# A change to a kernel

A Trainium2 kernel in raw Bass. Each change is traced through the code before it is run; then its result is given, and at the end why.

## The inputs

From the reference program:

~~~python
kernel_name = 'mk_hybrid_d1_jaxref_r8_a91dd8'
~~~

The reference program's inputs, by name, type and shape:

~~~text
L0_attn_a_hidden_states: float32 [8, 512, 128]
L0_attn_a_W_q: float32 [128, 128]
L0_attn_b_ln1_g: float32 [128]
L0_attn_b_ln1_b: float32 [128]
L0_attn_b_ln2_g: float32 [128]
L0_attn_b_ln2_b: float32 [128]
L0_attn_b_time_decay: float32 [128]
L0_attn_b_time_first: float32 [128]
L0_attn_b_time_mix_k: float32 [128]
L0_attn_b_time_mix_v: float32 [128]
L0_attn_b_time_mix_r: float32 [128]
L0_attn_b_att_Wk: float32 [128, 128]
L0_attn_b_att_Wv: float32 [128, 128]
L0_attn_b_att_Wr: float32 [128, 128]
L0_attn_b_att_Wo: float32 [128, 128]
L0_attn_b_cm_k: float32 [128]
L0_attn_b_cm_r: float32 [128]
L0_attn_b_ffn_Wk: float32 [512, 128]
L0_attn_b_ffn_Wr: float32 [128, 128]
L0_attn_b_ffn_Wv: float32 [128, 512]
L0_ffn_router_w: float32 [8, 128]
L0_ffn_router_b: float32 [8]
L0_ffn_w1: float32 [8, 128, 512]
L0_ffn_b1: float32 [8, 512]
L0_ffn_w2: float32 [8, 512, 128]
L0_ffn_b2: float32 [8, 128]
L0_ffn_gamma: float32 [128]
L0_ffn_beta: float32 [128]
~~~

## The kernel

This version passes the check below. Parts that the changes do not touch are left out, as marked.

~~~python
from contextlib import ExitStack
import concourse.bass as bass
from concourse import mybir
from concourse.alu_op_type import AluOpType as ALU
F32 = mybir.dt.float32
ACT = mybir.ActivationFunctionType
P = 128
EPS = 1e-5
MIN_LOG = -1e38
STAGES = 4
QUIET_UNTIL = 2
WARM_UP = 16
DMA = 16
VECTORS = ["ln1_g", "ln1_b", "ln2_g", "ln2_b", "decay", "first", "mix_k", "mix_v", "mix_r", "cm_k", "cm_r", "b2"]
class At:
    def __init__(self, values, offset, active=True, quiet=False):
        self.values, self.offset, self.active, self.quiet = values, offset, active, quiet
        self.done, self.before = values[1][offset + 1], values[1][offset]
        self.looped = not isinstance(self.before, int)
        self.later = self.looped or self.before > 0
        self.first = not self.later
    def count(self, more=0, each=1):
        return self.values[each][self.offset + more]
    def freed(self, users):
        return users[:1] if self.looped else [(s, n) for s, n in users if n > 0]
def step(program):
    def run(b, *args, **more):
        if b.active:
            program(b, *args, **more)
    return run
def hybrid_layer(nc, hidden, w_q, w1, w2, b1, wk, wv, wr, wo, f_wk, f_wr, f_wv, vectors, gamma, beta, out):
    B, T, C = hidden.shape
    J = T // P
    H = w1.shape[1] // P
    assert C == P and f_wk.shape[1] == H * P
    with ExitStack() as ctx:
        def sb(name, shape):
            return ctx.enter_context(nc.sbuf_tensor(name, shape, F32))
        def sem(name):
            return ctx.enter_context(nc.semaphore(name))
        def rows(name):
            return sb(name, [P, J, P])
        def cols(name):
            return sb(name, [P, T])
# ... lines 45 to 51 left out
        VEC = sb("VEC", [P, len(VECTORS)])
        GAMMA = sb("GAMMA", [P, C])
        BETA = sb("BETA", [P, J, C])
        IDENT = sb("IDENT", [P, P])
        ONE = sb("ONE", [P, 1])
        WDEC = sb("WDEC", [P, 1])
        WEXP = sb("WEXP", [P, 1])
        WROW = sb("WROW", [P, T])
        MEAN = sb("MEAN", [P, P])
# ... lines 61 to 63 left out
        K_EPS, K_NEG, K_RSQRT = (sb(n, [P, 2 * J]) for n in ("K_EPS", "K_NEG", "K_RSQRT"))
        def vec(name):
            n = VECTORS.index(name)
            return VEC[:, n:n + 1]
        banks = [ctx.enter_context(nc.psum_tensor(f"bank{n}", [P, T], F32)) for n in range(8)]
# ... lines 69 to 81 left out
        class Norm:
            def __init__(self, n, kind="plain"):
                self.stats = sb(n + "_stats", [P, J, 6])
                self.mv = sb(n + "_mv", [P, J, 2])
                self.ve = sb(n + "_ve", [P, 2 * J])
                self.tmp = sb(n + "_tmp", [P, J])
                self.carry = sb(n + "_carry", [P, 1])
                self.nm = sb(n + "_nm", [P, J])
                self.rs = sb(n + "_rs", [P, 2 * J])
                self.nb = sb(n + "_nb", [P, J])
                self.back = sb(n + "_back", [P, J])
                self.stats_done = sem(n + "_stats_done")
                self.mv_ready = sem(n + "_mv_ready")
                self.ve_ready = sem(n + "_ve_ready")
                self.rs_ready = sem(n + "_rs_ready")
                if kind != "scale only":
                    self.nb_ready = sem(n + "_nb_ready")
                if kind == "twice":
                    self.tmp_ready = sem(n + "_tmp_ready")
                    self.q_ready = sem(n + "_q_ready")
        class Ffn:
            def __init__(self, n, x, x_ready, y_out, out_used, banks):
                self.bank_T, self.bank_h, self.bank_z = banks["T"], banks["h"], banks["z"]
                self.z_rows = self.bank_z[:].rearrange("p (j c) -> p j c", j=J)
                self.x, self.x_ready = x, x_ready
                self.norm, self.znorm = Norm(n + "_y"), Norm(n + "_z", "scale only")
                self.xb, self.xb_ready = rows(n + "_xb"), sem(n + "_xb_ready")
                self.y, self.y_ready = rows(n + "_y"), sem(n + "_y_ready")
                self.yT_psum = sem(n + "_yT_psum")
                self.yTb, self.yTb_ready = cols(n + "_yTb"), sem(n + "_yTb_ready")
                self.h = sb(n + "_h", [P, H, T])
                self.h_psum = [sem(f"{n}_h{f}_psum") for f in range(H)]
                self.h_ready = [sem(f"{n}_h{f}_ready") for f in range(H)]
                self.z_psum = sem(n + "_z_psum")
                self.zg, self.zg_ready = rows(n + "_zg"), sem(n + "_zg_ready")
                self.out, self.out_ready = y_out, sem(n + "_out_ready")
                self.out_used = out_used
        X0, x0_loaded = rows("X0"), sem("x0_loaded")
        na = Norm("attn")
        XN, xn_ready = rows("XN"), sem("xn_ready")
        xnT_psum, xnT_ready = sem("xnT_psum"), sem("xnT_ready")
        XNT = cols("XNT")
        GRAM, gram_psum, gram_ready = sb("GRAM", [P, C]), sem("gram_psum"), sem("gram_ready")
        PROJ, proj_psum, proj_ready = sb("PROJ", [P, C]), sem("proj_psum"), sem("proj_ready")
        attn_psum = sem("attn_psum")
        X1, x1_ready = rows("X1"), sem("x1_ready")
        X2, X3, X4 = rows("X2"), rows("X3"), rows("X4")
        x2_kept = sem("x2_kept")
        stored = sem("stored")
        nt = Norm("tmix", "twice")
        X2K = rows("X2K")
        back_half, back_ready = sem("back_half"), sem("back_ready")
        N, n_ready = rows("N"), sem("n_ready")
        nT_psum = sem("nT_psum")
        XA, xa_ready = sb("XA", [P, T + 1]), sem("xa_ready")
# ... lines 137 to 159 left out
        o_psum = sem("o_psum")
        U1, u1_ready = rows("U1"), sem("u1_ready")
        X2U, x2u_ready = rows("X2U"), sem("x2u_ready")
        ncm = Norm("cmix")
        NC, nc_ready = rows("NC"), sem("nc_ready")
        ncT_psum = sem("ncT_psum")
        XC, xc_ready = sb("XC", [P, T + 1]), sem("xc_ready")
# ... lines 167 to 169 left out
        kk_psum = [sem(f"kk{f}_psum") for f in range(H)]
        KR, kr_ready = sb("KR", [P, H, T]), [sem(f"kr{f}_ready") for f in range(H)]
        KK, kk_ready = sb("KK", [P, H, T]), [sem(f"kk{f}_ready") for f in range(H)]
        kv_psum, r2_psum = sem("kv_psum"), sem("r2_psum")
# ... lines 174 to 180 left out
        f1 = Ffn("f1", X1, x1_ready, X2, [(x2_kept, DMA), (n_ready, 1)], f1_banks)
        f2 = Ffn("f2", X3, x3_ready, X4, [(stored, DMA)], f2_banks)
        x2_ready, x4_ready = f1.out_ready, f2.out_ready
        def each_iteration(engines, body, after_first=None, dma_counts=()):
            first, last = STAGES, B
# ... lines 186 to 189 left out
            def numbers(i):
                return {each: {k: max(0, min(i + k, B)) * each for k in span} for each in (1, DMA)}
# ... lines 192 to 196 left out
                def held(value, name):
                    register = engines.alloc_register(name)
                    engines.reg_mov(register, value)
                    return engines.snap(register)
# ... lines 201 to 211 left out
            def load_x0(b):
                if b.later:
                    sp.wait_ge(x1_ready, b.before)
                sp.dma_start(X0[:], of(x0_dram, b)).then_inc(x0_loaded, DMA)
            @step
            def keep_x2(b):
                sp.wait_ge(x2_ready, b.done)
                if b.later:
                    sp.wait_ge(x2u_ready, b.before)
                sp.dma_start(X2K[:], X2[:]).then_inc(x2_kept, DMA)
            @step
            def store(b):
                sp.wait_ge(x4_ready, b.done)
                sp.dma_start(of(out_dram, b), X4[:]).then_inc(stored, DMA)
            def of(dram, b):
                return dram[bass.ds(b.count() * T, T), :].rearrange("(j p) c -> p j c", p=P)
            def iteration(s0, s1, s2, s3):
                load_x0(s0)
                keep_x2(s2)
                store(s3)
# ... lines 232 to 247 left out
        def _(pool):
            pool.memset(K_EPS[:], EPS).then_inc(const_ready, 1)
            pool.memset(K_NEG[:], -1.0).then_inc(const_ready, 1)
            pool.memset(K_RSQRT[:], -0.5).then_inc(const_ready, 1)
            pool.memset(ONE[:], 1.0).then_inc(const_ready, 1)
            pool.memset(MEAN[:], 1.0 / C).then_inc(const_ready, 1)
# ... lines 254 to 261 left out
            @step
            def scale(b, n, users, with_bias=True):
                pool.wait_ge(n.mv_ready, b.done)
                for s in users:
                    if b.later:
                        pool.wait_ge(s, b.before)
                pool.tensor_tensor(n.ve[:, 0:J], n.mv[:, :, 1], K_EPS[:, 0:J], ALU.add).then_inc(n.ve_ready, 1)
                if with_bias:
                    pool.tensor_tensor(n.nm[:], n.mv[:, :, 0], K_NEG[:, 0:J], ALU.mult)
                pool.wait_ge(n.ve_ready, b.done)
                pool.tensor_tensor(n.rs[:, 0:J], n.ve[:, 0:J], K_RSQRT[:, 0:J], ALU.pow).then_inc(n.rs_ready, 1)
                if with_bias:
                    pool.wait_ge(n.rs_ready, b.done)
                    pool.tensor_tensor(n.nb[:], n.nm[:], n.rs[:, 0:J], ALU.mult).then_inc(n.nb_ready, 1)
            @step
            def scale_twice(b, n):
                pool.wait_ge(n.mv_ready, b.done)
                if b.later:
                    pool.wait_ge(back_ready, b.before)
                if b.later:
                    pool.wait_ge(n_ready, b.before)
                pool.tensor_tensor(n.ve[:, J:], n.mv[:, :, 1], K_EPS[:, 0:J], ALU.add).then_inc(n.ve_ready, 1)
                pool.tensor_tensor(n.nm[:], n.mv[:, :, 0], K_NEG[:, 0:J], ALU.mult)
                pool.wait_ge(n.ve_ready, b.done)
                pool.tensor_tensor(n.tmp[:], n.ve[:, J:], K_EPS[:, 0:J], ALU.mult).then_inc(n.tmp_ready, 1)
                pool.wait_ge(n.tmp_ready, b.done)
                pool.tensor_tensor(n.ve[:, 0:J], n.mv[:, :, 1], n.tmp[:], ALU.add).then_inc(n.q_ready, 1)
                pool.wait_ge(n.q_ready, b.done)
                pool.tensor_tensor(n.rs[:], n.ve[:], K_RSQRT[:], ALU.pow).then_inc(n.rs_ready, 1)
                pool.wait_ge(n.rs_ready, b.done)
                pool.tensor_tensor(n.nb[:], n.nm[:], n.rs[:, 0:J], ALU.mult).then_inc(n.nb_ready, 1)
            @step
            def back_scale(b, n):
                pool.wait_ge(n.rs_ready, b.done)
                if b.later:
                    pool.wait_ge(u1_ready, b.before)
                pool.tensor_tensor(n.tmp[:], n.ve[:, 0:J], n.rs[:, 0:J], ALU.mult).then_inc(back_half, 1)
                pool.wait_ge(back_half, b.done)
                pool.tensor_tensor(n.back[:], n.tmp[:], n.rs[:, J:], ALU.mult).then_inc(back_ready, 1)
            def iteration(s0, s1, s2, s3):
                scale(s0, na, [xn_ready])
                scale(s1, f1.znorm, [f1.out_ready], with_bias=False)
                scale(s2, ncm, [nc_ready])
                scale_twice(s1, nt)
                scale(s3, f2.znorm, [f2.out_ready], with_bias=False)
                back_scale(s1, nt)
                scale(s0, f1.norm, [f1.y_ready])
                scale(s2, f2.norm, [f2.y_ready])
            each_iteration(pool, iteration)
        @block.vector
        def _(dve):
            v = nc.vector
            @step
            def stats(b, n, src, src_ready, each=1):
                dve.wait_ge(src_ready, b.count(1, each))
                if b.later:
                    dve.wait_ge(n.mv_ready, b.before)
                for j in range(J):
                    last = v.bn_stats(n.stats[:, j, :], src[:, j, :])
                last.then_inc(n.stats_done, 1)
            @step
            def mean_var(b, n, scale_ready):
                if b.later:
                    dve.wait_ge(scale_ready, b.before)
                dve.wait_ge(n.stats_done, b.done)
                v.memset(n.carry[:], 0.0)
                for j in range(J):
                    last = v.bn_aggr(n.mv[:, j, :], n.stats[:, j, :])
                last.then_inc(n.mv_ready, 1)
            @step
            def attn_out(b):
                dve.wait_ge(attn_psum, b.done)
                if b.later:
                    dve.wait_ge(f1.y_ready, b.before)
                if b.later:
                    dve.wait_ge(f1.xb_ready, b.before)
                v.tensor_tensor(X1[:], bank_aA[:].rearrange("p (j c) -> p j c", j=J), X0[:], ALU.add).then_inc(x1_ready, 1)
            @step
            def ffn_residual(b, f):
                if b.first:
                    dve.wait_ge(loaded["ffn"], 5 * DMA)
                dve.wait_ge(f.x_ready, b.done)
                if b.later:
                    dve.wait_ge(f.out_ready, b.before)
                v.tensor_tensor(f.xb[:], f.x[:], BETA[:], ALU.add).then_inc(f.xb_ready, 1)
            @step
            def ffn_gain(b, f):
                if b.first:
                    dve.wait_ge(loaded["ffn"], 5 * DMA)
                dve.wait_ge(f.z_psum, b.done)
                if b.later:
                    dve.wait_ge(f.out_ready, b.before)
                v.tensor_tensor(f.zg[:], f.z_rows, GAMMA[:].unsqueeze(1).broadcast_to([P, J, C]), ALU.mult).then_inc(f.zg_ready, 1)
            @step
            def ffn_out(b, f):
                dve.wait_ge(f.znorm.rs_ready, b.done)
                dve.wait_ge(f.zg_ready, b.done)
                dve.wait_ge(f.xb_ready, b.done)
                for s, each in f.out_used:
                    if b.later:
                        dve.wait_ge(s, b.count(0, each))
                for j in range(J):
                    last = v.scalar_tensor_tensor(f.out[:, j, :], f.zg[:, j, :], f.znorm.rs[:, j:j + 1], f.xb[:, j, :],
                                                  ALU.mult, ALU.add)
                last.then_inc(f.out_ready, 1)
            @step
            def change(b, x, x_ready, diff, diff_ready, diff_used):
                dve.wait_ge(x_ready, b.done)
                for s in diff_used:
                    if b.later:
                        dve.wait_ge(s, b.before)
                v.tensor_tensor(diff[:], x[:, 1:], x[:, 0:T], ALU.subtract).then_inc(diff_ready, 1)
            @step
            def mix(b, x, diff, diff_ready, weight, dst, dst_ready, dst_used):
                dve.wait_ge(diff_ready, b.done)
                if b.later:
                    dve.wait_ge(dst_used, b.before)
                v.scalar_tensor_tensor(dst[:], diff[:], vec(weight), x[:, 0:T], ALU.mult, ALU.add).then_inc(dst_ready, 1)
            @step
            def running_max(b):
                dve.wait_ge(k_psum, b.done)
                if b.later:
                    dve.wait_ge(diff_ready, b.before)
                v.tensor_tensor_scan(PP[:, 1:], WROW[:], bank_k[:], MIN_LOG, ALU.add, ALU.max).then_inc(pp_ready, 1)
            @step
            def differences(b):
# ... lines 388 to 390 left out
                if b.later:
                    dve.wait_ge(high_ready, b.before)
                v.scalar_tensor_tensor(DIFF[:, 0, :], PP[:, 0:T], WDEC[:], bank_k[:], ALU.add, ALU.subtract)
                v.scalar_tensor_tensor(DIFF[:, 1, :], bank_k[:], vec("first"), PP[:, 0:T],
                                       ALU.add, ALU.subtract).then_inc(diff_ready, 1)
            @step
            def exponents_low(b):
                dve.wait_ge(diff_ready, b.done)
                if b.later:
                    dve.wait_ge(ea_ready, b.before)
                v.tensor_scalar(LOW[:], DIFF[:], 0.0, None, ALU.min).then_inc(low_ready, 1)
            @step
            def exponents_high(b):
                dve.wait_ge(diff_ready, b.done)
                if b.later:
                    dve.wait_ge(eb_ready, b.before)
                v.tensor_scalar(HIGH[:], DIFF[:], 0.0, None, ALU.max).then_inc(high_ready, 1)
            @step
            def new_values(b):
                dve.wait_ge(eb_ready, b.done)
                dve.wait_ge(v_psum, b.done)
                if b.later:
                    dve.wait_ge(ab_ready, b.before)
                v.tensor_tensor(EV[:], EB[:, 0, :], bank_v[:], ALU.mult).then_inc(ev_ready, 1)
            @step
            def first_values(b):
                dve.wait_ge(ea_ready, b.done)
                dve.wait_ge(v_psum, b.done)
                if b.later:
                    dve.wait_ge(nd_ready, b.before)
                v.tensor_tensor(EA[:, 1, :], EA[:, 2, :], bank_v[:], ALU.mult).then_inc(m2_ready, 1)
            @step
            def denominator_sum(b):
                dve.wait_ge(ea_ready, b.done)
                dve.wait_ge(eb_ready, b.done)
                if b.later:
                    dve.wait_ge(m1_ready, b.before)
                v.tensor_tensor_scan(AB[:, 1, 1:], EA[:, 0, :], EB[:, 0, :], 0.0, ALU.mult, ALU.add).then_inc(b_ready, 1)
            @step
            def numerator_sum(b):
                dve.wait_ge(ev_ready, b.done)
                dve.wait_ge(ea_ready, b.done)
                if b.later:
                    dve.wait_ge(m1_ready, b.before)
                v.tensor_tensor_scan(AB[:, 0, 1:], EA[:, 0, :], EV[:], 0.0, ALU.mult, ALU.add).then_inc(ab_ready, 1)
            @step
            def weighted(b):
                dve.wait_ge(b_ready, b.done)
                dve.wait_ge(ab_ready, b.done)
                if b.later:
                    dve.wait_ge(nd_ready, b.before)
                v.tensor_tensor(M1[:], AB[:, :, 0:T], EB[:, 1:2, :].broadcast_to([P, 2, T]), ALU.mult).then_inc(m1_ready, 1)
            @step
            def with_current(b):
# ... lines 445 to 448 left out
                if b.later:
                    dve.wait_ge(dn_ready, b.before)
                v.tensor_tensor(ND[:], M1[:], EA[:, 1:3, :], ALU.add).then_inc(nd_ready, 1)
            @step
            def gate_sum(b):
                dve.wait_ge(nd_ready, b.done)
                dve.wait_ge(er_ready, b.done)
                if b.later:
                    dve.wait_ge(ld_ready, b.before)
                v.scalar_tensor_tensor(DN[:], ER[:], 1.0, ND[:, 1, :], ALU.add, ALU.mult).then_inc(dn_ready, 1)
            @step
            def gate_log(b):
                dve.wait_ge(ld_ready, b.done)
                if b.later:
                    dve.wait_ge(rc_ready, b.before)
                v.scalar_tensor_tensor(RL[:], bank_r[:], 0.0, LD[:], ALU.min, ALU.subtract).then_inc(rl_ready, 1)
            @step
            def gated(b):
                dve.wait_ge(rc_ready, b.done)
                if b.later:
                    dve.wait_ge(o_psum, b.before)
                v.tensor_tensor(RW[:], ND[:, 0, :], RC[:], ALU.mult).then_inc(rw_ready, 1)
            @step
            def tmix_out(b):
                dve.wait_ge(o_psum, b.done)
                dve.wait_ge(back_ready, b.done)
                if b.later:
                    dve.wait_ge(nc_ready, b.before)
                if b.later:
                    dve.wait_ge(x2u_ready, b.before)
                o = bank_o[:].rearrange("p (j c) -> p j c", j=J)
                for j in range(J):
                    last = v.scalar_tensor_tensor(U1[:, j, :], N[:, j, :], nt.back[:, j:j + 1], o[:, j, :],
                                                  ALU.mult, ALU.add)
                last.then_inc(u1_ready, 1)
            @step
            def tmix_residual(b):
                dve.wait_ge(u1_ready, b.done)
                dve.wait_ge(x2_kept, b.count(1, DMA))
                if b.later:
                    dve.wait_ge(x3_ready, b.before)
                v.tensor_tensor(X2U[:], X2K[:], U1[:], ALU.add).then_inc(x2u_ready, 1)
            @step
            def cgate_log(b):
                dve.wait_ge(ld2_ready, b.done)
                if b.later:
                    dve.wait_ge(sg_ready, b.before)
                v.scalar_tensor_tensor(RL2[:], bank_r2[:], 0.0, LD2[:], ALU.min, ALU.subtract).then_inc(rl2_ready, 1)
            @step
            def cmix_gated(b):
                dve.wait_ge(sg_ready, b.done)
                dve.wait_ge(kv_psum, b.done)
                if b.later:
                    dve.wait_ge(x3_ready, b.before)
                v.tensor_tensor(KVS[:], bank_kv[:], SG[:], ALU.mult).then_inc(kvs_ready, 1)
            @step
            def cmix_out(b):
                dve.wait_ge(kvs_ready, b.done)
                dve.wait_ge(x2u_ready, b.done)
                if b.later:
                    dve.wait_ge(f2.y_ready, b.before)
                if b.later:
                    dve.wait_ge(f2.xb_ready, b.before)
                v.tensor_tensor(X3[:], KVS[:].rearrange("p (j c) -> p j c", j=J), X2U[:], ALU.add).then_inc(x3_ready, 1)
            def iteration(s0, s1, s2, s3):
                with_current(s2)
                gate_sum(s2)
                stats(s0, na, X0, x0_loaded, each=DMA)
                gate_log(s2)
                mean_var(s0, na, na.nb_ready)
                stats(s1, f1.znorm, f1.z_rows, f1.z_psum)
                gated(s2)
                ffn_gain(s1, f1)
                mean_var(s1, f1.znorm, f1.znorm.rs_ready)
                tmix_out(s2)
                stats(s2, ncm, U1, u1_ready)
                mean_var(s2, ncm, ncm.nb_ready)
                ffn_out(s1, f1)
                ffn_residual(s3, f2)
                stats(s1, nt, X2, x2_ready)
                mean_var(s1, nt, back_ready)
                attn_out(s0)
                tmix_residual(s2)
                stats(s0, f1.norm, X1, f1.x_ready)
                change(s2, XC, xc_ready, DC, dc_ready, [xk2_ready, xr2_ready])
                mix(s2, XC, DC, dc_ready, "cm_r", XR2, xr2_ready, r2_psum)
                mean_var(s0, f1.norm, f1.norm.nb_ready)
                mix(s2, XC, DC, dc_ready, "cm_k", XK2, xk2_ready, kk_psum[H - 1])
                stats(s3, f2.znorm, f2.z_rows, f2.z_psum)
                ffn_residual(s0, f1)
                ffn_gain(s3, f2)
                change(s1, XA, xa_ready, DX, dx_ready, [xk_ready, xv_ready, xr_ready])
                mean_var(s3, f2.znorm, f2.znorm.rs_ready)
                mix(s1, XA, DX, dx_ready, "mix_k", XK, xk_ready, k_psum)
                mix(s1, XA, DX, dx_ready, "mix_v", XV, xv_ready, v_psum)
                mix(s1, XA, DX, dx_ready, "mix_r", XR, xr_ready, r_psum)
                running_max(s1)
                cgate_log(s2)
                differences(s1)
                ffn_out(s3, f2)
                exponents_low(s1)
                cmix_gated(s2)
                exponents_high(s1)
                cmix_out(s2)
                stats(s2, f2.norm, X3, f2.x_ready)
                denominator_sum(s1)
                new_values(s1)
                mean_var(s2, f2.norm, f2.norm.nb_ready)
                numerator_sum(s1)
                first_values(s1)
                weighted(s1)
# ... lines 560 to 576 left out
            def decay_along_tokens():
# ... lines 578 to 581 left out
                dve.wait_ge(decay_row, 1)
                v.tensor_scalar(WROW[:], WROW[:], WDEC[:], None, ALU.add).then_inc(decay_row, 1)
                dve.wait_ge(decay_row, 2)
                centre_ffn()
            each_iteration(dve, iteration, after_first=decay_along_tokens, dma_counts=(1, -1, -3))
        @block.scalar
        def _(act):
            a = nc.scalar
            @step
            def normed(b, n, src, dst, dst_ready, dst_used):
                act.wait_ge(n.nb_ready, b.done)
                for s in dst_used:
                    if b.later:
                        act.wait_ge(s, b.before)
                for j in range(J):
                    last = a.activation(dst[:, j, :], src[:, j, :], ACT.Identity, scale=n.rs[:, j:j + 1], bias=n.nb[:, j:j + 1])
                last.then_inc(dst_ready, 1)
            @step
            def evacuate(b, src, src_ready, dst, dst_ready, dst_used):
                act.wait_ge(src_ready, b.done)
                for s in dst_used:
                    if b.later:
                        act.wait_ge(s, b.before)
                a.activation(dst, src, ACT.Copy).then_inc(dst_ready, 1)
            @step
            def evacuate_affine(b, src_ready, bank, dst, gain, shift, dst_ready, dst_used):
                act.wait_ge(src_ready, b.done)
                for s in dst_used:
                    if b.later:
                        act.wait_ge(s, b.before)
                a.activation(dst[:, 1:], bank[:], ACT.Identity, scale=vec(gain), bias=vec(shift)).then_inc(dst_ready, 1)
            @step
            def ffn_y_bias(b, f):
                act.wait_ge(f.yT_psum, b.done)
                if b.first:
                    act.wait_ge(b2_centred, 1)
                if b.later:
                    act.wait_ge(f.z_psum, b.before)
                a.activation(f.yTb[:], f.bank_T[:], ACT.Identity, bias=B2C[:]).then_inc(f.yTb_ready, 1)
            @step
            def ffn_relu(b, f, n):
                if b.first:
                    act.wait_ge(b1_ready, 1)
                act.wait_ge(f.h_psum[n], b.done)
                if b.later:
                    act.wait_ge(f.z_psum, b.before)
                a.activation(f.h[:, n, :], f.bank_h[n][:], ACT.Relu, bias=B1C[:, n:n + 1]).then_inc(f.h_ready[n], 1)
            @step
            def exp_low(b):
                act.wait_ge(low_ready, b.done)
                if b.later:
                    act.wait_ge(nd_ready, b.before)
                a.activation(EA[:, 0:3:2, :], LOW[:], ACT.Exp).then_inc(ea_ready, 1)
            @step
            def exp_high(b):
                act.wait_ge(high_ready, b.done)
                if b.later:
                    act.wait_ge(m1_ready, b.before)
                a.activation(EB[:], HIGH[:], ACT.Exp, scale=-1.0).then_inc(eb_ready, 1)
            @step
            def one(b, dst, src, func, src_ready, dst_ready, dst_used, **more):
                act.wait_ge(src_ready, b.done)
                if b.later:
                    act.wait_ge(dst_used, b.before)
                a.activation(dst[:], src[:], func, **more).then_inc(dst_ready, 1)
            @step
            def cmix_relu(b, n):
                act.wait_ge(kk_psum[n], b.done)
                if b.later:
                    act.wait_ge(kk_ready[n], b.before)
                a.activation(KR[:, n, :], bank_kk[n][:], ACT.Relu).then_inc(kr_ready[n], 1)
            @step
            def cmix_square(b, n):
                act.wait_ge(kr_ready[n], b.done)
                if b.later:
                    act.wait_ge(kv_psum, b.before)
                a.activation(KK[:, n, :], KR[:, n, :], ACT.Square).then_inc(kk_ready[n], 1)
            def iteration(s0, s1, s2, s3):
                cmix_square(s3, 2)
                cmix_square(s3, 3)
                one(s3, SG, RL2, ACT.Exp, rl2_ready, sg_ready, kvs_ready)
                normed(s1, f1.norm, X1, f1.y, f1.y_ready, [f1.yT_psum])
                exp_low(s2)
                ffn_y_bias(s1, f1)
                exp_high(s2)
                one(s2, AR, bank_r, ACT.Abs, r_psum, ar_ready, er_ready)
                ffn_relu(s1, f1, 0)
                ffn_relu(s1, f1, 1)
                one(s2, ER, AR, ACT.Exp, ar_ready, er_ready, dn_ready, scale=-1.0)
                ffn_relu(s1, f1, 2)
                normed(s3, f2.norm, X3, f2.y, f2.y_ready, [f2.yT_psum])
                ffn_relu(s1, f1, 3)
                one(s2, LD, DN, ACT.Ln, dn_ready, ld_ready, rl_ready)
                ffn_y_bias(s3, f2)
                one(s2, RC, RL, ACT.Exp, rl_ready, rc_ready, rw_ready)
                ffn_relu(s3, f2, 2)
                normed(s0, na, X0, XN, xn_ready, [xnT_psum, gram_psum])
                ffn_relu(s3, f2, 0)
                ffn_relu(s3, f2, 1)
                evacuate(s0, bank_aG[:, 0:C], gram_psum, GRAM[:], gram_ready, [proj_psum])
                evacuate(s0, bank_aT[:], xnT_psum, XNT[:], xnT_ready, [attn_psum])
                evacuate(s0, bank_aP[:, 0:C], proj_psum, PROJ[:], proj_ready, [attn_psum])
                normed(s2, ncm, U1, NC, nc_ready, [ncT_psum])
                ffn_relu(s3, f2, 3)
                evacuate_affine(s2, ncT_psum, bank_cT, XC, "ln2_g", "ln2_b", xc_ready, [xk2_ready, xr2_ready])
                normed(s1, nt, X2, N, n_ready, [nT_psum, u1_ready])
                one(s2, AR2, bank_r2, ACT.Abs, r2_psum, ar2_ready, er2_ready)
                evacuate_affine(s1, nT_psum, bank_tT, XA, "ln1_g", "ln1_b", xa_ready, [xk_ready, xv_ready, xr_ready])
                one(s2, ER2, AR2, ACT.Exp, ar2_ready, er2_ready, ld2_ready, scale=-1.0)
                cmix_relu(s2, 1)
                cmix_relu(s2, 0)
                one(s2, LD2, ER2, ACT.Ln, er2_ready, ld2_ready, rl2_ready, bias=ONE[:])
                cmix_square(s2, 0)
                cmix_relu(s2, 2)
                cmix_square(s2, 1)
                cmix_relu(s2, 3)
            a.preload_act_table_set("natural_log_exp_and_others")
            act.wait_ge(loaded["first"], 2 * DMA)
            a.activation(WEXP[:], vec("decay"), ACT.Exp).then_inc(decay_exp, 1)
            act.wait_ge(decay_exp, 1)
            a.mul(WDEC[:], WEXP[:], -1.0).then_inc(decay_ready, 1)
            act.wait_ge(const_ready, 6)
            act.wait_ge(pads_ready, 4)
            each_iteration(act, iteration)
        @block.tensor
        def _(pe):
            t_ = nc.tensor
            def warm_up(b, norm, bank):
                if b.quiet:
                    pe.wait_ge(norm.mv_ready, b.done)
                    for _ in range(WARM_UP):
                        t_.transpose(bank[:, 0:P], IDENT[:], IDENT[:])
            def transposed(src, bank, done):
                for j in range(J):
                    last = t_.transpose(bank[:, j * P:(j + 1) * P], src[:, j, :], IDENT[:])
                last.then_inc(done, 1)
            @step
            def attn_transpose(b, users):
                for s, count in b.freed(users):
                    pe.wait_ge(s, count)
                warm_up(b, na, bank_aT)
                pe.wait_ge(xn_ready, b.done)
                transposed(XN, bank_aT, xnT_psum)
            @step
            def attn_gram(b, users):
                pe.wait_ge(xn_ready, b.done)
                for s, count in b.freed(users):
                    pe.wait_ge(s, count)
                for j in range(J):
                    last = t_.matmul(bank_aG[:, 0:C], XN[:, j, :], XN[:, j, :], start=(j == 0), stop=(j == J - 1))
                last.then_inc(gram_psum, 1)
            @step
            def attn_proj(b, users):
                if b.first:
                    pe.wait_ge(loaded["first"], 2 * DMA)
                pe.wait_ge(gram_ready, b.done)
                for s, count in b.freed(users):
                    pe.wait_ge(s, count)
                t_.matmul(bank_aP[:, 0:C], Wq[:], GRAM[:], start=True, stop=True).then_inc(proj_psum, 1)
            @step
            def attn_apply(b, users):
                pe.wait_ge(proj_ready, b.done)
                pe.wait_ge(xnT_ready, b.done)
                for s, count in b.freed(users):
                    pe.wait_ge(s, count)
                for j in range(J):
                    last = t_.matmul(bank_aA[:, j * C:(j + 1) * C], XNT[:, j * P:(j + 1) * P], PROJ[:], start=True, stop=True)
                last.then_inc(attn_psum, 1)
            @step
            def ffn_transpose(b, f, users):
                for s, count in b.freed(users):
                    pe.wait_ge(s, count)
                warm_up(b, f.norm, f.bank_T)
                pe.wait_ge(f.y_ready, b.done)
                transposed(f.y, f.bank_T, f.yT_psum)
            @step
            def ffn_hidden(b, f, n, users):
                if b.first:
                    pe.wait_ge(loaded["ffn"], 5 * DMA)
                pe.wait_ge(f.yTb_ready, b.done)
                for s, count in b.freed(users):
                    pe.wait_ge(s, count)
                t_.matmul(f.bank_h[n][:], W1[:, n * P:(n + 1) * P], f.yTb[:], start=True, stop=True).then_inc(f.h_psum[n], 1)
            @step
            def ffn_start(b, f, users):
                pe.wait_ge(f.yTb_ready, b.done)
                for s, count in b.freed(users):
                    pe.wait_ge(s, count)
                for j in range(J):
                    t_.matmul(f.bank_z[:, j * C:(j + 1) * C], f.yTb[:, j * P:(j + 1) * P], IDENT[:], start=(j == 0), stop=False,
                              is_transpose=True, skip_group_check=True)
            @step
            def ffn_down(b, f, n):
                if b.first:
                    pe.wait_ge(w2_centred, 1)
                pe.wait_ge(f.h_ready[n], b.done)
                for j in range(J):
                    last = t_.matmul(f.bank_z[:, j * C:(j + 1) * C], f.h[:, n, j * P:(j + 1) * P], W2[:, n, :], start=False,
                                     stop=(n == H - 1), skip_group_check=True)
                if n == H - 1:
                    last.then_inc(f.z_psum, 1)
            @step
            def tmix_transpose(b, users):
                for s, count in b.freed(users):
                    pe.wait_ge(s, count)
                warm_up(b, nt, bank_tT)
                pe.wait_ge(n_ready, b.done)
                transposed(N, bank_tT, nT_psum)
            @step
            def tmix_product(b, x, x_ready, w, bank, done, users):
                if b.first:
                    pe.wait_ge(loaded["tmix"], 4 * DMA)
                pe.wait_ge(x_ready, b.done)
                for s, count in b.freed(users):
                    pe.wait_ge(s, count)
                t_.matmul(bank[:], w[:], x[:], start=True, stop=True).then_inc(done, 1)
            @step
            def tmix_o(b, users):
                if b.first:
                    pe.wait_ge(loaded["tmix"], 4 * DMA)
                pe.wait_ge(rw_ready, b.done)
                for s, count in b.freed(users):
                    pe.wait_ge(s, count)
                for j in range(J):
                    last = t_.matmul(bank_o[:, j * C:(j + 1) * C], RW[:, j * P:(j + 1) * P], Wo[:], start=True, stop=True)
                last.then_inc(o_psum, 1)
            @step
            def cmix_transpose(b, users):
                for s, count in b.freed(users):
                    pe.wait_ge(s, count)
                warm_up(b, ncm, bank_cT)
                pe.wait_ge(nc_ready, b.done)
                transposed(NC, bank_cT, ncT_psum)
            @step
            def cmix_up(b, n, users):
                if b.first:
                    pe.wait_ge(loaded["cmix"], 3 * DMA)
                pe.wait_ge(xk2_ready, b.done)
                for s, count in b.freed(users):
                    pe.wait_ge(s, count)
                t_.matmul(bank_kk[n][:], FWk[:, n * P:(n + 1) * P], XK2[:], start=True, stop=True).then_inc(kk_psum[n], 1)
            @step
            def cmix_down(b, n, users=()):
                if b.first:
                    pe.wait_ge(loaded["cmix"], 3 * DMA)
                pe.wait_ge(kk_ready[n], b.done)
                for s, count in b.freed(users):
                    pe.wait_ge(s, count)
                for j in range(J):
                    last = t_.matmul(bank_kv[:, j * C:(j + 1) * C], KK[:, n, j * P:(j + 1) * P], FWv[:, n, :],
                                     start=(n == 0 and j == 0), stop=(n == H - 1), skip_group_check=True)
                if n == H - 1:
                    last.then_inc(kv_psum, 1)
            @step
            def cmix_r(b, users):
                if b.first:
                    pe.wait_ge(loaded["cmix"], 3 * DMA)
                pe.wait_ge(xr2_ready, b.done)
                for s, count in b.freed(users):
                    pe.wait_ge(s, count)
                for j in range(J):
                    last = t_.matmul(bank_r2[:, j * C:(j + 1) * C], XR2[:, j * P:(j + 1) * P], FWr[:], start=True, stop=True)
                last.then_inc(r2_psum, 1)
            def iteration(s0, s1, s2, s3):
                cmix_down(s3, 1)
                cmix_down(s3, 2)
                cmix_down(s3, 3)
                tmix_product(s2, XR, xr_ready, Wr, bank_r, r_psum,
                             [(kr_ready[0], s2.before), (x1_ready, s0.before), (proj_ready, s0.before), (rl_ready, s2.before)])
                ffn_transpose(s1, f1, [(kr_ready[2], s2.before), (f1.zg_ready, s1.before), (f1.yTb_ready, s1.before)])
                tmix_product(s2, XV, xv_ready, Wv, bank_v, v_psum,
                             [(xa_ready, s1.before), (f2.h_ready[1], s3.before), (f1.h_ready[3], s1.before), (m2_ready, s2.before)])
                ffn_hidden(s1, f1, 1,
                           [(diff_ready, s1.before), (kr_ready[1], s2.before), (f2.h_ready[3], s3.before), (f2.yTb_ready, s3.before), (f1.h_ready[1], s1.before)])
                ffn_hidden(s1, f1, 0,
                           [(f2.zg_ready, s3.before), (xnT_ready, s0.before), (f2.h_ready[0], s3.before), (f1.h_ready[2], s1.before), (f1.h_ready[0], s1.before)])
                ffn_start(s1, f1, [(f1.yTb_ready, s1.done), (kr_ready[2], s2.before), (f1.zg_ready, s1.before)])
                ffn_hidden(s1, f1, 2,
                           [(f1.h_ready[0], s1.done), (f2.zg_ready, s3.before), (xnT_ready, s0.before), (f2.h_ready[0], s3.before), (f1.h_ready[2], s1.before)])
                ffn_down(s1, f1, 0)
                ffn_hidden(s1, f1, 3,
                           [(m2_ready, s2.done), (xa_ready, s1.before), (f2.h_ready[1], s3.before), (f1.h_ready[3], s1.before)])
                ffn_down(s1, f1, 1)
                ffn_transpose(s3, f2,
                              [(f1.h_ready[1], s1.done), (diff_ready, s1.before), (kr_ready[1], s2.before), (f2.h_ready[3], s3.before), (f2.yTb_ready, s3.before)])
                ffn_down(s1, f1, 2)
                ffn_down(s1, f1, 3)
                ffn_hidden(s3, f2, 0,
                           [(f1.h_ready[2], s1.done), (f1.h_ready[0], s1.done), (f2.zg_ready, s3.before), (xnT_ready, s0.before), (f2.h_ready[0], s3.before)])
                ffn_hidden(s3, f2, 2, [(rl2_ready, s2.before), (f2.h_ready[2], s3.before)])
                tmix_o(s2, [(kr_ready[3], s2.before), (xc_ready, s2.before), (u1_ready, s2.before)])
                ffn_hidden(s3, f2, 3,
                           [(f2.yTb_ready, s3.done), (f1.h_ready[1], s1.done), (diff_ready, s1.before), (kr_ready[1], s2.before), (f2.h_ready[3], s3.before)])
                ffn_hidden(s3, f2, 1,
                           [(f1.h_ready[3], s1.done), (m2_ready, s2.done), (xa_ready, s1.before), (f2.h_ready[1], s3.before)])
                attn_transpose(s0,
                               [(f2.h_ready[0], s3.done), (f1.h_ready[2], s1.done), (f1.h_ready[0], s1.done), (f2.zg_ready, s3.before), (xnT_ready, s0.before)])
                attn_gram(s0, [(kvs_ready, s2.before), (gram_ready, s0.before)])
                attn_proj(s0,
                          [(rl_ready, s2.done), (kr_ready[0], s2.before), (x1_ready, s0.before), (proj_ready, s0.before)])
                ffn_start(s3, f2,
                          [(xnT_ready, s0.done), (f2.h_ready[0], s3.done), (f1.h_ready[2], s1.done), (f1.h_ready[0], s1.done), (f2.zg_ready, s3.before)])
                attn_apply(s0,
                           [(proj_ready, s0.done), (rl_ready, s2.done), (kr_ready[0], s2.before), (x1_ready, s0.before)])
                ffn_down(s3, f2, 0)
                cmix_transpose(s2, [(u1_ready, s2.done), (kr_ready[3], s2.before), (xc_ready, s2.before)])
                ffn_down(s3, f2, 1)
                ffn_down(s3, f2, 2)
                ffn_down(s3, f2, 3)
                cmix_r(s2, [(f2.h_ready[2], s3.done), (rl2_ready, s2.before)])
                tmix_transpose(s1,
                               [(f2.h_ready[1], s3.done), (f1.h_ready[3], s1.done), (m2_ready, s2.done), (xa_ready, s1.before)])
                cmix_up(s2, 1,
                        [(f2.h_ready[3], s3.done), (f2.yTb_ready, s3.done), (f1.h_ready[1], s1.done), (diff_ready, s1.before), (kr_ready[1], s2.before)])
                cmix_up(s2, 0,
                        [(x1_ready, s0.done), (proj_ready, s0.done), (rl_ready, s2.done), (kr_ready[0], s2.before)])
                cmix_up(s2, 2, [(f1.zg_ready, s1.done), (f1.yTb_ready, s1.done), (kr_ready[2], s2.before)])
                cmix_up(s2, 3, [(xc_ready, s2.done), (u1_ready, s2.done), (kr_ready[3], s2.before)])
                tmix_product(s1, XK, xk_ready, Wk, bank_k, k_psum,
                             [(kr_ready[1], s2.done), (f2.h_ready[3], s3.done), (f2.yTb_ready, s3.done), (f1.h_ready[1], s1.done), (diff_ready, s1.before)])
                cmix_down(s2, 0, [(gram_ready, s0.done), (kvs_ready, s2.before)])
            def centre_ffn():
                pe.wait_ge(const_ready, 6)
                pe.wait_ge(loaded["first"], 2 * DMA)
                t_.matmul(banks[7][:, 0:1], MEAN[:], vec("b2"), start=True, stop=True).then_inc(b2_mean_psum, 1)
                pe.wait_ge(loaded["ffn"], 5 * DMA)
                pe.wait_ge(b2_centred, 1)
                for n in range(H):
                    last = t_.matmul(banks[7][:, 2 + n:3 + n], W1[:, n * P:(n + 1) * P], B2C[:], start=True, stop=True)
                last.then_inc(b1_part_psum, 1)
            pe.wait_ge(ident_ready, 1)
            each_iteration(pe, iteration, after_first=centre_ffn)
def kernel(**inputs):
# ... lines 915 to 921 left out
    C = hidden.shape[2]
    J = hidden.shape[1] // P
# ... lines 924 to 927 left out
    laid = {
# ... lines 929 to 933 left out
        "gamma": np.tile(ffn["gamma"], (P, 1)), "beta": np.tile(ffn["beta"], (P, J)),
    }
    nc = bacc.Bacc("TRN2", target_bir_lowering=False, num_devices=1)
    arrays, args = {}, []
    for name, a in laid.items():
        a = np.ascontiguousarray(a)
        arrays["in_" + name] = a
        args.append(nc.dram_tensor("in_" + name, a.shape, mybir.dt.from_np(a.dtype), kind="ExternalInput").ap())
    args.append(nc.dram_tensor("out_x", hidden.shape, F32, kind="ExternalOutput").ap())
# ... lines 943 to 945 left out
~~~

## The check

Each version is built for the chip and then run in the instruction-level simulator with its race detector on. The run must end, and the outputs must be finite and agree with the reference within bounds. A version can fail by a data race, a semaphore race, a deadlock, NaN or inf, wrong values, a read of memory that it has not written, or a refusal by the build. The simulator fills memory that was never written with NaN and refuses most reads of bytes that still belong to an earlier tile.

## Change 1, to the kernel above

~~~diff
--- before.py
+++ after.py
@@ -105,6 +105,7 @@
                 self.z_rows = self.bank_z[:].rearrange("p (j c) -> p j c", j=J)
                 self.x, self.x_ready = x, x_ready
                 self.norm, self.znorm = Norm(n + "_y"), Norm(n + "_z", "scale only")
+                self.sq, self.var = rows(n + "_sq"), sb(n + "_var", [P, J])
                 self.xb, self.xb_ready = rows(n + "_xb"), sem(n + "_xb_ready")
                 self.y, self.y_ready = rows(n + "_y"), sem(n + "_y_ready")
                 self.yT_psum = sem(n + "_yT_psum")
@@ -274,6 +275,15 @@
                     pool.wait_ge(n.rs_ready, b.done)
                     pool.tensor_tensor(n.nb[:], n.nm[:], n.rs[:, 0:J], ALU.mult).then_inc(n.nb_ready, 1)
             @step
+            def ffn_scale(b, f):
+                n = f.znorm
+                pool.wait_ge(n.mv_ready, b.done)
+                if b.later:
+                    pool.wait_ge(f.out_ready, b.before)
+                pool.tensor_tensor(n.ve[:, 0:J], f.var[:], K_EPS[:, 0:J], ALU.add).then_inc(n.ve_ready, 1)
+                pool.wait_ge(n.ve_ready, b.done)
+                pool.tensor_tensor(n.rs[:, 0:J], n.ve[:, 0:J], K_RSQRT[:, 0:J], ALU.pow).then_inc(n.rs_ready, 1)
+            @step
             def scale_twice(b, n):
                 pool.wait_ge(n.mv_ready, b.done)
                 if b.later:
@@ -300,10 +310,10 @@
                 pool.tensor_tensor(n.back[:], n.tmp[:], n.rs[:, J:], ALU.mult).then_inc(back_ready, 1)
             def iteration(s0, s1, s2, s3):
                 scale(s0, na, [xn_ready])
-                scale(s1, f1.znorm, [f1.out_ready], with_bias=False)
+                ffn_scale(s1, f1)
                 scale(s2, ncm, [nc_ready])
                 scale_twice(s1, nt)
-                scale(s3, f2.znorm, [f2.out_ready], with_bias=False)
+                ffn_scale(s3, f2)
                 back_scale(s1, nt)
                 scale(s0, f1.norm, [f1.y_ready])
                 scale(s2, f2.norm, [f2.y_ready])
@@ -516,10 +526,8 @@
                 stats(s0, na, X0, x0_loaded, each=DMA)
                 gate_log(s2)
                 mean_var(s0, na, na.nb_ready)
-                stats(s1, f1.znorm, f1.z_rows, f1.z_psum)
                 gated(s2)
                 ffn_gain(s1, f1)
-                mean_var(s1, f1.znorm, f1.znorm.rs_ready)
                 tmix_out(s2)
                 stats(s2, ncm, U1, u1_ready)
                 mean_var(s2, ncm, ncm.nb_ready)
@@ -534,11 +542,9 @@
                 mix(s2, XC, DC, dc_ready, "cm_r", XR2, xr2_ready, r2_psum)
                 mean_var(s0, f1.norm, f1.norm.nb_ready)
                 mix(s2, XC, DC, dc_ready, "cm_k", XK2, xk2_ready, kk_psum[H - 1])
-                stats(s3, f2.znorm, f2.z_rows, f2.z_psum)
                 ffn_residual(s0, f1)
                 ffn_gain(s3, f2)
                 change(s1, XA, xa_ready, DX, dx_ready, [xk_ready, xv_ready, xr_ready])
-                mean_var(s3, f2.znorm, f2.znorm.rs_ready)
                 mix(s1, XA, DX, dx_ready, "mix_k", XK, xk_ready, k_psum)
                 mix(s1, XA, DX, dx_ready, "mix_v", XV, xv_ready, v_psum)
                 mix(s1, XA, DX, dx_ready, "mix_r", XR, xr_ready, r_psum)
@@ -619,6 +625,14 @@
                     act.wait_ge(f.z_psum, b.before)
                 a.activation(f.yTb[:], f.bank_T[:], ACT.Identity, bias=B2C[:]).then_inc(f.yTb_ready, 1)
             @step
+            def ffn_var(b, f):
+                act.wait_ge(f.z_psum, b.done)
+                if b.later:
+                    act.wait_ge(f.znorm.rs_ready, b.before)
+                for j in range(J):
+                    last = a.activation(f.sq[:, j, :], f.z_rows[:, j, :], ACT.Square, scale=C ** -0.5, accum_out=f.var[:, j:j + 1])
+                last.then_inc(f.znorm.mv_ready, 1)
+            @step
             def ffn_relu(b, f, n):
                 if b.first:
                     act.wait_ge(b1_ready, 1)
@@ -671,6 +685,7 @@
                 ffn_relu(s1, f1, 2)
                 normed(s3, f2.norm, X3, f2.y, f2.y_ready, [f2.yT_psum])
                 ffn_relu(s1, f1, 3)
+                ffn_var(s1, f1)
                 one(s2, LD, DN, ACT.Ln, dn_ready, ld_ready, rl_ready)
                 ffn_y_bias(s3, f2)
                 one(s2, RC, RL, ACT.Exp, rl_ready, rc_ready, rw_ready)
@@ -685,6 +700,7 @@
                 ffn_relu(s3, f2, 3)
                 evacuate_affine(s2, ncT_psum, bank_cT, XC, "ln2_g", "ln2_b", xc_ready, [xk2_ready, xr2_ready])
                 normed(s1, nt, X2, N, n_ready, [nT_psum, u1_ready])
+                ffn_var(s3, f2)
                 one(s2, AR2, bank_r2, ACT.Abs, r2_psum, ar2_ready, er2_ready)
                 evacuate_affine(s1, nT_psum, bank_tT, XA, "ln1_g", "ln1_b", xa_ready, [xk_ready, xv_ready, xr_ready])
                 one(s2, ER2, AR2, ACT.Exp, ar2_ready, er2_ready, ld2_ready, scale=-1.0)
@@ -848,16 +864,16 @@
                 cmix_down(s3, 3)
                 tmix_product(s2, XR, xr_ready, Wr, bank_r, r_psum,
                              [(kr_ready[0], s2.before), (x1_ready, s0.before), (proj_ready, s0.before), (rl_ready, s2.before)])
-                ffn_transpose(s1, f1, [(kr_ready[2], s2.before), (f1.zg_ready, s1.before), (f1.yTb_ready, s1.before)])
+                ffn_transpose(s1, f1, [(kr_ready[2], s2.before), (f1.zg_ready, s1.before), (f1.znorm.mv_ready, s1.before), (f1.yTb_ready, s1.before)])
                 tmix_product(s2, XV, xv_ready, Wv, bank_v, v_psum,
                              [(xa_ready, s1.before), (f2.h_ready[1], s3.before), (f1.h_ready[3], s1.before), (m2_ready, s2.before)])
                 ffn_hidden(s1, f1, 1,
                            [(diff_ready, s1.before), (kr_ready[1], s2.before), (f2.h_ready[3], s3.before), (f2.yTb_ready, s3.before), (f1.h_ready[1], s1.before)])
                 ffn_hidden(s1, f1, 0,
-                           [(f2.zg_ready, s3.before), (xnT_ready, s0.before), (f2.h_ready[0], s3.before), (f1.h_ready[2], s1.before), (f1.h_ready[0], s1.before)])
-                ffn_start(s1, f1, [(f1.yTb_ready, s1.done), (kr_ready[2], s2.before), (f1.zg_ready, s1.before)])
+                           [(f2.zg_ready, s3.before), (f2.znorm.mv_ready, s3.before), (xnT_ready, s0.before), (f2.h_ready[0], s3.before), (f1.h_ready[2], s1.before), (f1.h_ready[0], s1.before)])
+                ffn_start(s1, f1, [(f1.yTb_ready, s1.done), (kr_ready[2], s2.before), (f1.zg_ready, s1.before), (f1.znorm.mv_ready, s1.before)])
                 ffn_hidden(s1, f1, 2,
-                           [(f1.h_ready[0], s1.done), (f2.zg_ready, s3.before), (xnT_ready, s0.before), (f2.h_ready[0], s3.before), (f1.h_ready[2], s1.before)])
+                           [(f1.h_ready[0], s1.done), (f2.zg_ready, s3.before), (f2.znorm.mv_ready, s3.before), (xnT_ready, s0.before), (f2.h_ready[0], s3.before), (f1.h_ready[2], s1.before)])
                 ffn_down(s1, f1, 0)
                 ffn_hidden(s1, f1, 3,
                            [(m2_ready, s2.done), (xa_ready, s1.before), (f2.h_ready[1], s3.before), (f1.h_ready[3], s1.before)])
@@ -867,7 +883,7 @@
                 ffn_down(s1, f1, 2)
                 ffn_down(s1, f1, 3)
                 ffn_hidden(s3, f2, 0,
-                           [(f1.h_ready[2], s1.done), (f1.h_ready[0], s1.done), (f2.zg_ready, s3.before), (xnT_ready, s0.before), (f2.h_ready[0], s3.before)])
+                           [(f1.h_ready[2], s1.done), (f1.h_ready[0], s1.done), (f2.zg_ready, s3.before), (f2.znorm.mv_ready, s3.before), (xnT_ready, s0.before), (f2.h_ready[0], s3.before)])
                 ffn_hidden(s3, f2, 2, [(rl2_ready, s2.before), (f2.h_ready[2], s3.before)])
                 tmix_o(s2, [(kr_ready[3], s2.before), (xc_ready, s2.before), (u1_ready, s2.before)])
                 ffn_hidden(s3, f2, 3,
@@ -875,12 +891,12 @@
                 ffn_hidden(s3, f2, 1,
                            [(f1.h_ready[3], s1.done), (m2_ready, s2.done), (xa_ready, s1.before), (f2.h_ready[1], s3.before)])
                 attn_transpose(s0,
-                               [(f2.h_ready[0], s3.done), (f1.h_ready[2], s1.done), (f1.h_ready[0], s1.done), (f2.zg_ready, s3.before), (xnT_ready, s0.before)])
+                               [(f2.h_ready[0], s3.done), (f1.h_ready[2], s1.done), (f1.h_ready[0], s1.done), (f2.zg_ready, s3.before), (f2.znorm.mv_ready, s3.before), (xnT_ready, s0.before)])
                 attn_gram(s0, [(kvs_ready, s2.before), (gram_ready, s0.before)])
                 attn_proj(s0,
                           [(rl_ready, s2.done), (kr_ready[0], s2.before), (x1_ready, s0.before), (proj_ready, s0.before)])
                 ffn_start(s3, f2,
-                          [(xnT_ready, s0.done), (f2.h_ready[0], s3.done), (f1.h_ready[2], s1.done), (f1.h_ready[0], s1.done), (f2.zg_ready, s3.before)])
+                          [(xnT_ready, s0.done), (f2.h_ready[0], s3.done), (f1.h_ready[2], s1.done), (f1.h_ready[0], s1.done), (f2.zg_ready, s3.before), (f2.znorm.mv_ready, s3.before)])
                 attn_apply(s0,
                            [(proj_ready, s0.done), (rl_ready, s2.done), (kr_ready[0], s2.before), (x1_ready, s0.before)])
                 ffn_down(s3, f2, 0)
@@ -895,7 +911,7 @@
                         [(f2.h_ready[3], s3.done), (f2.yTb_ready, s3.done), (f1.h_ready[1], s1.done), (diff_ready, s1.before), (kr_ready[1], s2.before)])
                 cmix_up(s2, 0,
                         [(x1_ready, s0.done), (proj_ready, s0.done), (rl_ready, s2.done), (kr_ready[0], s2.before)])
-                cmix_up(s2, 2, [(f1.zg_ready, s1.done), (f1.yTb_ready, s1.done), (kr_ready[2], s2.before)])
+                cmix_up(s2, 2, [(f1.zg_ready, s1.done), (f1.znorm.mv_ready, s1.done), (f1.yTb_ready, s1.done), (kr_ready[2], s2.before)])
                 cmix_up(s2, 3, [(xc_ready, s2.done), (u1_ready, s2.done), (kr_ready[3], s2.before)])
                 tmix_product(s1, XK, xk_ready, Wk, bank_k, k_psum,
                              [(kr_ready[1], s2.done), (f2.h_ready[3], s3.done), (f2.yTb_ready, s3.done), (f1.h_ready[1], s1.done), (diff_ready, s1.before)])
~~~

### Trace

1. The diff, hunk by hunk.
   - `Ffn` gains `self.sq` (`rows`, `[P, J, P]`) and `self.var` (`[P, J]`), both SBUF.
   - Pool gains `ffn_scale`, which reads `f.var` and writes `n.ve[:, 0:J]` and `n.rs[:, 0:J]`. It uses `mv_ready`, `out_ready`, `ve_ready` and `rs_ready`.
   - Pool's `iteration` replaces both `scale(..., f.znorm, ...)` calls with `ffn_scale`, at the same places.
   - Vector drops `stats` and `mean_var` on `f1.znorm` and `f2.znorm`.
   - Scalar gains `ffn_var`: J `Square` activations from `f.z_rows` (PSUM bank z) into `f.sq`, with `accum_out=f.var[:, j:j + 1]`, incrementing `znorm.mv_ready`.
   - `ffn_var(s1, f1)` is placed after `ffn_relu(s1, f1, 3)`, and `ffn_var(s3, f2)` after `normed(s1, nt, ...)`.
   - Tensor adds `(f1.znorm.mv_ready, ...)` or `(f2.znorm.mv_ready, ...)` to eight lists.

2. Arithmetic. Is a mean square the variance that `bn_aggr` gave? `scale=C ** -0.5` gives (z/√128)², and the sum over 128 columns is mean(z²). This equals the variance only if each row of z has mean zero. z is y plus `B2C`, transposed by `ffn_start`, plus `h @ W2`. y comes from `normed`, so its mean is zero. `ffn_y_bias` uses `B2C` under `b2_centred`, and `ffn_down` waits on `w2_centred`. The body that centres is left out. The printed `ffn_out` already scales z without subtracting a mean, which gives the right norm only when z is centred. The values therefore agree up to rounding.

3. Operand legality. Scalar may read PSUM fp32 and write SBUF. The Trainium skill's ScalarE tables page says the accumulator output adds the fp32 results along the free dimension and works with SBUF or PSUM operands. Each of the J instructions has its own column of `var`. Pool reads `f.var` `[P, J]`, `K_EPS[:, 0:J]` and `n.ve`, all SBUF. `Square` is already used beside `Exp` and `Ln` in `cmix_square`. Space grows by two 2 KiB tiles and 32 bytes.

4. `var` and `sq` across iterations. Writes of `var` for b = 1 wait for `znorm.rs_ready` ≥ 1. That increment comes from the `pow`, which waited for `ve_ready` ≥ 1, which the add that read `var` increments. So `act.wait_ge(f.znorm.rs_ready, b.before)` closes overwrite-before-read, at b = 0 trivially and at the last b with B-1. `sq` has no reader; its earlier writer is ordered through the same chain, `mv_ready` then `rs_ready`.

5. `ve` and `rs`. `ffn_scale` for b waits `out_ready` ≥ b. `ffn_out` of the previous block waited for `rs_ready`, so the old `rs` has been read and the old `ve` consumed before either is rewritten. `mv_ready` has one incrementer now, `ffn_var`; the old one is gone for znorm. `stats_done` of znorm is left without users, and no printed wait remains on it.

6. Deadlock for f1. `ffn_var(s1, f1)` waits for `z_psum` at b.done. Tensor reaches `ffn_down(s1, f1, 3)` after `ffn_transpose(s3, f2)`, which needs `f2.y_ready`; Scalar issues `normed(s3, ...)` before `ffn_var`. It also needs `h_ready[3]`, issued just before, and `m2_ready` at s2.done. `first_values` for that block needs `exp_low(s2)`, also earlier on Scalar. No wait leads back to an instruction behind `ffn_var`.

7. Deadlock for f2. `z_psum` of f2 comes after `cmix_transpose(s2)`, which needs `nc_ready`, and after `ffn_start(s3)`, which needs `xnT_ready` at s0.done. `attn_apply` needs `proj_ready`. All three are earlier on Scalar. `ffn_down` for f2 needs `ffn_relu(s3, f2, 0..3)`, earlier too. `normed(s1, nt)` needs Pool's `scale_twice`, which stands before `ffn_scale(s3, f2)`. Vector's `ffn_out(s3, f2)` comes late and Pool can serve it. The order has no cycle.

8. Bank reuse by Tensor. f1's z bank is rewritten by `ffn_transpose(s1, f1)`, `ffn_start(s1, f1)` and `cmix_up(s2, 2)`: all three lists carry `f1.znorm.mv_ready`. Entries naming `f2.zg_ready` are in `ffn_hidden(s1, f1, 0)`, `ffn_hidden(s1, f1, 2)`, `ffn_hidden(s3, f2, 0)`, `attn_transpose` and `ffn_start(s3, f2)`: all five now carry `f2.znorm.mv_ready`. The new reader is held apart from every later matmul write: by these entries in the trips that are not looped, and in looped trips, where `freed` keeps only a list's first entry, by Tensor's waits on later Scalar increments.

9. Is the new reader held apart from the other reader of bank z? Vector's `ffn_gain` has
   `dve.wait_ge(f.z_psum, b.done)` and `dve.wait_ge(f.out_ready, b.before)`, then reads `f.z_rows`.
   Scalar's `ffn_var` has `act.wait_ge(f.z_psum, b.done)` and `act.wait_ge(f.znorm.rs_ready, b.before)`, then reads `f.z_rows`.
   For b = 0 both are released by the same increment of `z_psum` to 1, and no other wait applies apart from the weights load. For a middle b, say 3, both wait for `z_psum` ≥ 4 plus counts of block 2. `ffn_var` does not wait for `zg_ready`, and `ffn_gain` does not wait for `mv_ready`. The first join is `ffn_out`, after both.

10. Could some other path order them? Before the change, `stats` and `ffn_gain` both ran on Vector, so its queue kept them apart. Now `ffn_gain(s1, f1)` follows `gated(s2)`, which waits on `rc_ready`. Scalar issues `one(s2, RC, ...)` after `ffn_var(s1, f1)`. Scalar's queue is FIFO, so for f1 with s2 active, `rc_ready` at s2.done follows `ffn_var(s1, f1)` of the same iteration, and the f1 pair is ordered in the steady state. This corrects step 9 for f1 in middle trips. In the first trip with s1 active but s2 inactive, `gated` is skipped and the order is lost.

11. The f2 pair. `ffn_gain(s3, f2)` follows `ffn_residual(s0, f1)` and `mix(s2, ..., "cm_k", ...)` on Vector. The mix needs `xc_ready`, from `evacuate_affine(s2)`, which Scalar issues before `ffn_var(s3, f2)`. Nothing on Vector before `ffn_gain(s3)` waits for anything Scalar does after `ffn_var(s3)`, and `ffn_var(s3)` waits for nothing after `ffn_gain(s3)`. The f2 pair is unordered in every trip.

12. Does reading against reading matter? The Trainium skill's PSUM page says two engines on the same bank and quadrant at once raise `PSUM_COLLISION`, ScalarE read with VectorE read included, and that colliding readers mostly get wrong data. Both instructions cover all 128 partitions of one bank. The printed baseline orders its Scalar and Vector readers: `gate_log` reads `bank_r` after `ld_ready`, which descends from the Abs read. Whether the simulator's detector counts two reads is the open part; the check's data-race class names bank conflicts.

13. Weighing. Arithmetic, buffers, semaphores and reuse lists close. One fault stands: unordered Scalar and Vector reads of f2's z bank in every iteration, and of f1's in the first trips. The forecast is a PSUM bank conflict, with a pass if the detector ignores read pairs.

Verdict before the run: it fails with a data race (chance of passing: 45 in 100).

### Result

The version failed with a data race.

~~~text
PsumBankConflict: PSUM bank conflict (core 0): Activation READ(bank6) and the earlier DVE READ(bank6) both use PSUM bank 6, partitions 0-31, and nothing orders them: the earlier instruction is DVE instruction #46 and engine Activation is only synchronized with DVE instructions through #36.
Prior Instruction I-549 : DVE TensorTensor wait:S[f1_z_psum]>=1 out=[dt.float32@f1_zg_set:[[512, 128], [1, 512]]] in=[dt.float32@bank6_set:[[512, 128], [1, 512]], dt.float32@GAMMA_set:[[128, 128], [0, 4], [1, 128]]] op=AluOpType.mult  update:S[f1_zg_ready]++1
Current Instruction I-1521 : ACT Activation wait:S[f1_z_psum]>=1 out=[dt.float32@f1_sq_set:[[512, 128], [1, 128]], dt.float32@f1_var_set:[[4, 128], [1, 1]]] in=[dt.float32@bank6_set:[[512, 128], [1, 128]], 0, 0.08838834764831845, 0] func=ActivationFunctionType.Square 
~~~

## Trying a fix

Steps 9 to 11 found this: I-549 is `ffn_gain`, I-1521 `ffn_var`, both reading bank6 after `f1_z_psum` ≥ 1. Each pair needs one order. Vector must wait on `mv_ready`: `ffn_var` waiting on `zg_ready` would deadlock through `gated(s2)`. The shared `ffn_gain` mends f2 too.

~~~diff
--- before.py
+++ after.py
@@ -360,4 +360,5 @@
                     dve.wait_ge(loaded["ffn"], 5 * DMA)
                 dve.wait_ge(f.z_psum, b.done)
+                dve.wait_ge(f.znorm.mv_ready, b.done)
                 if b.later:
                     dve.wait_ge(f.out_ready, b.before)
~~~

The last Square of block b increments `mv_ready`, so waiting for `b.done` puts all four Scalar reads before `ffn_gain`, for f1 and f2. Scalar reaches `ffn_var(s3, f2)` through `normed(s1, nt, ...)`, whose Vector producers precede `ffn_gain(s3, f2)`, so no cycle appears. No count or space changes. The remaining risk is a hidden fault in the left-out centring or in the accumulator output; a pass is likely. Chance of passing: 87 in 100.

The patched version passed the check.

The pass confirms the added wait in `ffn_gain` and shows no deadlock; no chip ran it. It cures the fault for f1 and f2, giving up only the freedom to multiply before the squares. `z_psum` there is now redundant. "Vector must wait on `mv_ready`" is too strong; that `ffn_var` waiting on `zg_ready` in every block would deadlock holds for f1 with the calls where they stand. For f2, `ffn_var` could wait on `zg_ready`, as nothing on Vector before `ffn_gain(s3, f2)` needs later Scalar work.

## Why change 1 failed

The rule is the Trainium skill's, on its PSUM page: two engines may not use one bank and quadrant at once, and two reads count. A shared wait on the producer releases both readers without ordering them. In the passing kernel `stats` and `ffn_gain` both stood on Vector, whose queue kept them apart. A chip would be harmed if the reads overlap: the page measured `PSUM_COLLISION` for such pairs, with colliding readers mostly getting wrong data.

The trace in hindsight. Steps 9 to 11 decided it. Step 10's first trip, with s1 active and s2 inactive, is the one in the message.

One clause of step 12 is false: the printed check lists a data race but does not name bank conflicts. Step 12 left open whether the detector counts two reads; the message settles that it does. Step 9's middle-trip claim for f1 was corrected in step 10. Step 13 speaks of f1's first trips, but it is one trip, that of block 0: from the next trip on s2 is active and `gated(s2)` gives the order.

The f2 pair of step 11 was not reported; the printed lines show no order for it, and the wait added in the shared `ffn_gain` covers it too. With that wait `zg_ready` implies `mv_ready`, so the entries added to the eight reuse lists, three for f1 and five for f2, are redundant in the patched version. Step 2 rested on the left-out centring code; the pass of the patched version, which keeps `ffn_var`, supports it.

To carry over. When a read of a PSUM bank moves to another engine, check its order against every remaining reader on another engine that shares a quadrant of that bank, as well as the writers, including the first trips where a neighbouring stage that supplied the order is inactive.
